# A change to a kernel

A Trainium2 kernel in Tile for eight cores. Each change is traced through the code before it is run; then its result is given, and at the end why.

## The inputs

From the reference program:

~~~python
kernel_name = 'mk_flamingo_gated_d1_seqx_r2_9a6f6f'
~~~

The reference program's inputs, by name, type and shape, before any split over the cores:

~~~text
x: bfloat16 [4, 1024, 1024]
ctx_1024: bfloat16 [4, 1024, 512]
g_xattn: bfloat16 [1]
g_ffn: bfloat16 [1]
L0_xattn_in_proj_w: bfloat16 [1024, 512]
L0_xattn_conv_w: bfloat16 [1024, 1, 4]
L0_xattn_conv_b: bfloat16 [1024]
L0_xattn_x_proj_w: bfloat16 [64, 1024]
L0_xattn_dt_proj_w: bfloat16 [1024, 32]
L0_xattn_dt_proj_b: bfloat16 [1024]
L0_xattn_A_log: bfloat16 [1024, 16]
L0_xattn_D: bfloat16 [1024]
L0_ffn_router_w: bfloat16 [1024, 16]
L0_ffn_router_b: bfloat16 [16]
L0_ffn_expert_w: bfloat16 [1024, 1024]
L0_ffn_expert_b: bfloat16 [1024]
~~~

## The kernel

This version passes the check below. Parts that the changes do not touch are left out, as marked.

~~~python
from contextlib import ExitStack
from concourse import mybir
import concourse.bass as bass
from concourse.masks import make_identity
F = mybir.dt.float32
B = mybir.dt.bfloat16
A = mybir.AluOpType
ACT = mybir.ActivationFunctionType
AX = mybir.AxisListType
G = [list(range(8))]
LAG = 2
LEAD = 3
DVE_PRODUCTS = (6, 11, 17, 43, 63)
CHUNKS = ((0, 256), (256, 512), (768, 256))
def input_shard_spec():
    bt = ("core_b", "hbm")
    return {
        "ctx_1024": (bt, None, None),
        "L0_xattn_in_proj_w": ("core_a", None),
        "L0_xattn_conv_w": ("core_a", None, None),
        "L0_xattn_conv_b": ("core_a",),
        "L0_xattn_x_proj_w": (None, "core_a"),
# ... lines 23 to 27 left out
class Queue:
    def __init__(self, eng, order, behind):
        self.eng, self.order, self.behind, self.prev = eng, order, behind, None
    def __getattr__(self, name):
        call = getattr(self.eng, name)
        def issue(*args, **kw):
            one = call(*args, **kw)
            if self.order[0]:
                if self.prev is not None:
                    self.behind(one, self.prev)
                self.prev = one
            return one
        return issue
def kernel(tc, ins, outs):
    nc = tc.nc
    order = [False]
    def behind(one, two):
        info = mybir.DependencyInfo(mybir.DependencyClass.NoSync, mybir.DependencyReason.DATA)
        tc.add_manual_dep(one.ins, two.ins.name, info, reason="queue order")
    V, S, PE, PL = (Queue(e, order, behind) for e in (nc.vector, nc.scalar, nc.tensor, nc.gpsimd))
    out = outs[0]
    x = ins["x"]
    NTT = 4
    pid_sp = nc.sync.partition_id()
    pid_v = nc.vector.partition_id()
    with ExitStack() as stack:
        cp = stack.enter_context(tc.sbuf_pool(name="const", bufs=1))
        pp = stack.enter_context(tc.psum_pool(name="ps", bufs=2))
        rot = [0]
        early = [True]
        wide = [("db", "y", "db", "g")]
        count = dict(db=2, y=1, g=1, x1=2)
        def psg(dt=F):
            rot[0] += 1
            k = wide[0][rot[0] % len(wide[0])] if early[0] else "g"
            w = (1024 if k == "db" else 512) * (1 if dt == F else 2)
            if k != "db":
                w = 512
            return pp.tile([128, w], dt, tag=k, name="psg", bufs=count[k])[:, 0:512]
        ident = cp.tile([128, 128], B, name="ident")
        make_identity(nc, ident[:])
        ones = cp.tile([128, 128], B, name="ones")
        V.memset(ones[:], 1.0)
        mhalf = cp.tile([128, 1], F, name="mhalf")
        V.memset(mhalf[:], -0.5)
        slots = [cp.tile([128, 8192], B, name=f"slot{i}") for i in range(4)]
        slot4 = cp.tile([128, 8220], B, name="slot4")
        ctxn = slots[2][:, 0:4096].rearrange("p (a b) -> p a b", a=8)
        ctx_r = ins["ctx_1024"].rearrange("o (t p) c -> p (o t) c", p=128)
        wt = cp.tile([128, 8, 1024], B, name="wt")
# ... lines 78 to 82 left out
        cw = cp.tile([128, 4, 4], B, name="cw")
# ... lines 84 to 86 left out
        alog = cp.tile([128, 4, 16], B, name="alog")
        nc.sync.dma_start(out=alog[:], in_=ins["L0_xattn_A_log"].rearrange("(t p) n -> p t n", p=128))
        cols = cp.tile([128, 3, 4], B, name="cols")
        for i, k in enumerate(("conv_b", "dt_proj_b", "D")):
            nc.sync.dma_start(out=cols[:, i, :], in_=ins["L0_xattn_" + k].rearrange("(t p) -> p t", p=128))
        dpn = cp.tile([128, 4, 32], B, name="dpn")
        nc.sync.dma_start(out=dpn[:], in_=ins["L0_xattn_dt_proj_w"].rearrange("(t p) c -> p t c", p=128))
        gcol = cp.tile([128, 2], B, name="gcol")
# ... lines 95 to 97 left out
        zx = cp.tile([128, 4, 1024], B, name="zx")
        rw = cp.tile([128, 8, 16], B, name="rw")
        r5 = cp.tile([5, 1040], B, name="r5")
        eb5 = slot4[0:5, 5132:6172]
        V.memset(eb5, 0.0)
        sel5 = cp.tile([128, 5], B, name="sel5")
# ... lines 104 to 106 left out
        m5 = cp.tile([128, 2], F, name="m5")
        xt = cp.tile([128, NTT, 1024], B, name="xt")
        x1s = xt
        pff = cp.tile([128, NTT, 1024], B, name="pff")
        colf = cp.tile([128, 3, 4], F, name="colf")
        cwf = cp.tile([128, 4, 4], F, name="cwf")
        PL.tensor_copy(out=cwf[:], in_=cw[:])
        cdg = slots[2][:, 6144:8192].rearrange("p (t k c) -> p t k c", t=4, k=4)
        ddg = cp.tile([128, 4, 128], B, name="ddg")
        gt = cp.tile([128, 2], F, name="gt")
        nA = cp.tile([128, 4, 16], F, name="nA")
        hl = cp.tile([128, 64], F, name="hl")
        ec = cp.tile([128, 4, 16], F, name="ec")
        cr = cp.tile([128, 64], B, name="cr")
        keyS = cp.tile([128, 8, NTT, 2], F, name="keyS")
        grs = cp.tile([128, NTT], F, name="grs")
        rbB = cp.tile([128, 16], B, name="rbB")
        csr = cp.tile([128, 16], F, name="csr")
        rst = cp.tile([128, NTT], F, name="rst")
        ipT = slots[2][:, 4096:6144].rearrange("p (t c) -> p t c", t=4)
        xpT = cp.tile([128, 4, 64], B, name="xpT")
        dpT = cp.tile([32, 512], B, name="dpT")
        gz = zx
        identF = cp.tile([128, 128], F, name="identF")
        par2 = cp.tile([128, 2], F, name="par2")
        thrh = cp.tile([128, 16], F, name="thrh")
        ramp = cp.tile([128, 16], F, name="ramp")
        off = cp.tile([128, 1], F, name="off")
        m1 = cp.tile([128, 128], B, name="m1")
        m1n = cp.tile([128, 128], B, name="m1n")
        mq = cp.tile([128, 128], B, name="mq")
        m2 = cp.tile([128, 128], B, name="m2")
        def search_consts():
            V.tensor_copy(out=identF[:], in_=ident[:])
            V.tensor_reduce(out=par2[:], in_=identF[:].rearrange("p (a b) -> p b a", b=2), axis=AX.X, op=A.add)
            V.tensor_reduce(out=thrh[:], in_=identF[:].rearrange("p (a b) -> p a b", b=8), axis=AX.X, op=A.add)
            for i in range(16):
                V.memset(ramp[:, i:i + 1], i + 1.0)
            V.tensor_tensor(
                out=m1[:].rearrange("p (a g b) -> p a g b", a=16, g=4),
                in0=thrh[:].unsqueeze(2).unsqueeze(3).to_broadcast([128, 16, 4, 2]),
                in1=par2[:].unsqueeze(1).unsqueeze(1).to_broadcast([128, 16, 4, 2]), op=A.mult,
            )
            V.memset(mq[:], 0.25 * 16.0 ** -6)
            V.tensor_scalar(out=m1n[:], in0=m1[:], scalar1=-0.5, scalar2=None, op0=A.mult)
            V.tensor_tensor(out=ramp[:], in0=ramp[:], in1=thrh[:], op=A.mult)
            V.tensor_reduce(out=off[:], in_=ramp[:], axis=AX.X, op=A.add)
            V.tensor_scalar(
                out=m2[:].rearrange("p (a b) -> p a b", b=2), in0=par2[:].unsqueeze(1).to_broadcast([128, 64, 2]),
                scalar1=0.25, scalar2=None, op0=A.mult,
            )
        def ip_transpose(k):
            ps = psg(B)
            for t in range(4):
                PE.transpose(ps[:, t * 128:(t + 1) * 128], ipn[:, t, k * 128:(k + 1) * 128], ident[:])
            V.tensor_copy(out=ipT[:, k, :], in_=ps[:])
        def small_transposes():
            ps = psg(B)
            for t in range(4):
                PE.transpose(ps[:, t * 64:(t + 1) * 64], xpn[:, t * 128:(t + 1) * 128], ident[0:64, 0:64])
            V.tensor_copy(out=xpT[:], in_=ps[:, 0:256].rearrange("p (t e) -> p t e", t=4))
            ps = psg(B)
            for t in range(4):
                PE.transpose(ps[0:32, t * 128:(t + 1) * 128], dpn[:, t, :], ident[:])
            V.tensor_copy(out=dpT[:], in_=ps[0:32, :])
        def conv_diag(t):
            for k in range(4):
                (PL if k > 1 else V).tensor_scalar(out=cdg[:, t, k, :], in0=ident[:], scalar1=cwf[:, t, k:k + 1], scalar2=None, op0=A.mult)
        def skip_diag(t):
            PL.tensor_scalar(out=ddg[:, t, :], in0=ident[:], scalar1=colf[:, 2, t:t + 1], scalar2=None, op0=A.mult)
        def load_z():
            nc.sync.dma_start(out=zx[:], in_=xflat[bass.ds((pid_sp % 4) * 1024 + (pid_sp // 4) * 512, 512), :].rearrange("(t p) c -> p t c", p=128))
            nc.sync.dma_start(out=ctxn[:, 2:8], in_=ctx_r[:, 2:8])
        def load_ffn(st):
            def load(**kw):
                behind(nc.sync.dma_start(**kw), st[0]["cdma"])
# ... lines 183 to 189 left out
            for l0, CH in CHUNKS:
                TOK = CH // 8
# ... lines 192 to 198 left out
        zmv = cp.tile([128, 4, 2], F, name="zmv")
        zst = cp.tile([128, 4, 2, 6], F, name="zst")
        zr = cp.tile([128, 4], F, name="zr")
        zb = cp.tile([128, 4], F, name="zb")
        def gate_stats(t):
            for h in range(2):
                V.bn_stats(out=zst[:, t, h, :], in_=zx[:, t, h * 512:(h + 1) * 512])
            V.bn_aggr(out=zmv[:, t, :], in_=zst[:, t].rearrange("p a b -> p (a b)"))
        def gate_fin():
            V.tensor_scalar(out=zr[:], in0=zmv[:, :, 1], scalar1=1e-5, scalar2=None, op0=A.add)
            PL.tensor_tensor(out=zr[:], in0=zr[:], in1=mhalf[:, 0:1].to_broadcast([128, 4]), op=A.pow)
        def gate_fin2():
            V.scalar_tensor_tensor(out=zb[:], in0=zmv[:, :, 0], scalar=-1.0, in1=zr[:], op0=A.mult, op1=A.mult)
        def ffn_consts():
            self = {}
            V.tensor_copy(out=m5[:, 0:1], in_=ident[:, 4:5])
            V.tensor_scalar(out=m5[:, 1:2], in0=m5[:, 0:1], scalar1=-1.0, scalar2=1.0, op0=A.mult, op1=A.add)
            hi = slot4[0:5, 7196:7708]
            lo = slot4[0:5, 6172:7196].bitcast(F)
            for o, n, src in ((0, 512, wt[:, :, 0:512]), (512, 512, wt[:, :, 512:1024]), (1024, 16, rw[:])):
                def mm(n=n, src=src):
                    self["ps"] = ps = psg()
                    for k in range(8):
                        PE.matmul(ps[0:5, 0:n], sel5[:], src[:, k, :], start=(k == 0), stop=(k == 7))
                def fix(o=o, n=n):
                    ps = self["ps"]
                    V.tensor_copy(out=hi[:, 0:n], in_=ps[0:5, 0:n])
                    V.tensor_tensor(out=lo[:, 0:n], in0=ps[0:5, 0:n], in1=hi[:, 0:n], op=A.subtract)
                    V.scalar_tensor_tensor(out=hi[:, 0:n], in0=hi[:, 0:n], scalar=m5[0:5, 1:2], in1=eb5[:, o:o + n], op0=A.mult, op1=A.add)
                    V.scalar_tensor_tensor(out=r5[:, o:o + n], in0=lo[:, 0:n], scalar=m5[0:5, 0:1], in1=hi[:, 0:n], op0=A.mult, op1=A.add)
                yield mm, fix
            def csum():
                ps = psg()
                for k in range(8):
                    PE.matmul(ps[:, 0:16], ones[:], rw[:, k, :], start=(k == 0), stop=(k == 7))
                S.copy(csr[:], ps[:, 0:16])
            yield csum, lambda: None
        tp = stack.enter_context(tc.sbuf_pool(name="tp", bufs=1))
        gx, gp = [None] * NTT, [None] * NTT
        sent = []
        def share(dst, src):
            with tc.collective(replica_groups=G, shared_outs=[dst], sems=1, stream=f"g{len(sent)}") as cc:
                inc = cc.remote_dma_broadcast_einops(dst, src, remote_sem=cc.sems[0], repeat="R p d -> S p R d")
                cc.wait_inc(cc.sems[0], inc, acquire=[dst])
                behind(cc.triggers[0], PL.prev)
                if sent:
                    behind(cc.triggers[0], sent[-1])
                sent.append(cc.triggers[0])
        with tc.sbuf_pool(name="ch", bufs=1) as q:
            st = [dict() for _ in CHUNKS]
            xcar = q.tile([128, 4, 3], B, name="xcar")
            def heat(n):
                for i in range(n):
                    PE.matmul(hot[0][:], ident[:], wt[:, i % 2, 0:512], start=True, stop=True)
            hot = [None]
            def prologue(c):
                l0, CH = CHUNKS[c]
                LB = CH // 128
                d = st[c]
                par = c % 2
                CM = 512
# ... lines 260 to 263 left out
                else:
                    u = q.tile([128, 4, CH], B, name=f"u{par}")
# ... lines 266 to 268 left out
                def evac(o, i):
                    if early[0] and ev[0] > 3:
                        V.tensor_copy(out=o, in_=i)
                    else:
                        S.copy(o, i)
                    ev[0] += 1
                def head():
                    if c == 0:
                        V.memset(xr[:, :, 0:3], 0.0)
                    else:
                        S.copy(xr[:, :, 0:3], xcar[:])
                def tr(k):
                    ps = psg(B)
                    for lb in range(LB):
                        PE.transpose(ps[:, lb * 128:(lb + 1) * 128], ctxn[:, l0 // 128 + lb, k * 128:(k + 1) * 128], ident[:])
                    evac(ctxT[:, k, 0:CH], ps[:, 0:CH])
                def ip(t):
                    ipm(t)
                    ipe(t)
                def ipe(t):
                    evac(xr[:, t, 3:3 + CH], d.pop(f"ip{t}")[:, 0:CH])
                def ipm(t):
                    d[f"ip{t}"] = ps = psg()
                    for k in range(4):
                        PE.matmul(ps[:, 0:CH], ipT[:, k, t * 128:(t + 1) * 128], ctxT[:, k, 0:CH], start=(k == 0), stop=(k == 3))
                def group(mm, func, outs_, col, t0=0, n=2):
                    ps = d.setdefault("ps", {})
                    def bank(t):
                        if CH == 256:
                            if t % 2 == 0:
                                ps["b"] = pp.tile([128, 512], F, tag="x1", name="one", bufs=2)
                            return ps["b"][:, t % 2 * 256:t % 2 * 256 + 256]
                        k, n = (("x1", 2), ("x1", 2), ("g", 1), ("x1", 2))[t]
                        return pp.tile([128, 512], F, tag=k, name="one", bufs=n)[:]
                    def act(t):
                        return S.activation(outs_[t], ps[t], func, bias=colf[:, col, t:t + 1])
                    first = 2 if CH == 512 else 3
                    for t in range(t0, t0 + n):
                        ps[t] = bank(t)
                        m = mm(ps[t], t)
                        if t == first:
                            info = mybir.DependencyInfo(mybir.DependencyClass.Sync, mybir.DependencyReason.DATA)
                            tc.add_manual_dep(act(0).ins, m.ins.name, info, reason="one table load for the four")
                        if t >= first:
                            for u_ in range(1 if t == first else t, t + 1):
                                act(u_)
                def conv(t0, n=2):
                    def mm(o, t):
                        for k in range(4):
                            m = PE.matmul(o, cdg[:, t, k, :], xr[:, t, k:k + CH], start=(k == 0), stop=(k == 3))
                        return m
                    group(mm, ACT.Silu, [u[:, t, :] for t in range(4)], 0, t0, n)
                def gates():
                    for t in range(4):
                        S.activation(gz[:, t, l0:l0 + CH], zx[:, t, l0:l0 + CH], ACT.Silu, scale=zr[:, t:t + 1], bias=zb[:, t:t + 1])
                def xproj():
                    S.copy(xcar[:], xr[:, :, CH:CH + 3])
                    ps = psg()
                    for t in range(4):
                        PE.matmul(ps[0:64, 0:CH], xpT[:, t, :], u[:, t, :], start=(t == 0), stop=(t == 3))
                    xdp = q.tile([64, CH], B, name=f"xdp{par}")
                    S.copy(xdp[:], ps[0:64, 0:CH])
                    d["xdp"] = xdp
                def ag():
                    xdp = d["xdp"]
                    xda = pff[0:64].rearrange("p a b -> p (a b)")[:, (1024 if c == 2 else 0):][:, 0:8 * CH].rearrange("p (r f) -> p r f", r=8)
                    with tc.collective(replica_groups=G, shared_outs=[xda], sems=1, stream=f"s{c}") as cc:
                        inc = cc.remote_dma_broadcast_einops(xda, xdp[:], remote_sem=cc.sems[0], repeat="R p f -> S p R f")
                        cc.wait_inc(cc.sems[0], inc, acquire=[xda])
                        if order[0]:
                            behind(cc.triggers[0], PL.prev)
                    d["xda"] = xda
                def xdsum():
                    xda = d["xda"]
                    xd = q.tile([64, CH], B, name=f"xd{par}")
                    pr = pid_v % 4
                    V.tensor_tensor(
                        out=xd[:],
                        in0=xda[:, bass.ds(pr, 1), :].rearrange("p o f -> p (o f)"),
                        in1=xda[:, bass.ds(pr + 4, 1), :].rearrange("p o f -> p (o f)"),
                        op=A.add,
                    )
                    d["xd"] = xd
                    cdr = nc.dram_tensor(f"cdr{c}", [16, CH], B)
                    nc.sync.dma_start(out=cdr[:, :], in_=xd[48:64, :])
                    BT = q.tile([128, LB, 16], B, name=f"BT{par}")
                    d["BT"] = BT
                    ps = psg(B)
                    for lb in range(LB):
                        PE.transpose(ps[:, lb * 16:(lb + 1) * 16], xd[32:48, lb * 128:(lb + 1) * 128], ident[32:48, 32:48])
                    S.copy(BT[:], ps[:, 0:LB * 16].rearrange("p (a b) -> p a b", a=LB))
                    d["dg"], d["cb"], d["du"] = [], [], []
                    for g in range(4):
                        if par:
                            cb = slots[1][:, g * 2048:(g + 1) * 2048].rearrange("p (a b) -> p a b", a=4)
                        else:
                            cb = q.tile([128, 4, CH], B, name=f"Cb{par}{g}")[:]
# ... lines 366 to 373 left out
                    else:
                        d["dt"] = q.tile([128, 4, CH], F, name=f"dt{par}")
                        d["duT"] = q.tile([128, LB, 512], B, name=f"duT{par}")
                def dgb(g):
                    if par:
                        dg = slots[0][:, g * 2048:(g + 1) * 2048].rearrange("p (a b c) -> p a b c", a=LB, b=4)
                    else:
                        dg = q.tile([128, LB, 4, 128], B, name=f"dg{par}{g}")[:]
                    PL.affine_select(
                        out=dg,
                        in_=d["BT"][:, :, 4 * g:4 * g + 4].unsqueeze(3).to_broadcast([128, LB, 4, 128]),
                        pattern=[[0, LB], [0, 4], [1, 128]], compare_op=A.is_equal, fill=0.0, base=0, channel_multiplier=-1,
                    )
                    d["dg"].append(dg)
                def dtp(part=None):
                    def mm(o, t):
                        return PE.matmul(o, dpT[:, t * 128:(t + 1) * 128], d["xd"][0:32, :], start=True, stop=True)
                    for t0, n in ((0, 3), (3, 1)):
                        if part is None or part == n:
                            group(mm, ACT.Softplus, [d["dt"][:, t, :] for t in range(4)], 1, t0, n)
                    if c and part != 3:
                        for t in range(4):
                            S.activation(ec[:, t, :], nA[:, t, :], ACT.Exp, scale=d["dt"][:, t, 0:1])
                def dup(t):
                    du = slot4[:, 4108 + t % 2 * CM:4108 + t % 2 * CM + CM]
                    V.tensor_tensor(out=du[:, 0:CH], in0=d["dt"][:, t, :], in1=u[:, t, :], op=A.mult)
                    (PL if c else V).memset(d["dt"][:, t, 0:1], 1e25)
                    d["du"].append(du)
                def duTp(t):
                    du = d["du"][t]
                    ps = psg(B)
                    for lb in range(LB):
                        PE.transpose(ps[:, lb * 128:(lb + 1) * 128], du[:, lb * 128:(lb + 1) * 128], ident[:])
                    (S.copy if c else V.tensor_copy)(d["duT"][:, :, t * 128:(t + 1) * 128], ps[:, 0:CH].rearrange("p (a b) -> p a b", a=LB))
                P = dict(head=head, conv0=lambda: conv(0), conv1=lambda: conv(2), dtA=lambda: dtp(3), dtB=lambda: dtp(1), gates=gates, xproj=xproj, ag=ag, xdsum=xdsum, dtp=dtp)
                for k in range(4):
# ... lines 410 to 418 left out
            def unit_exp(k):
                e = units[k]
                if e["c"] and e["n0"] == 0:
                    i = e["t"] * 16
                    PL.tensor_tensor(out=cr[:, i:i + 16], in0=ec[:, e["t"], :], in1=hl[:, i:i + 16], op=A.mult)
                e["dA"] = q.tile([128, e["NS"], e["CH"]], F, tag="dA", name="dA", bufs=LEAD + 1)
                for s in range(e["NS"]):
                    n = e["n0"] + s
                    S.activation(e["dA"][:, s, :], st[e["c"]]["dt"][:, e["t"], :], ACT.Exp, scale=nA[:, e["t"], n:n + 1])
            def unit_db(k):
                e = units[k]
                CH, t, d = e["CH"], e["t"], st[e["c"]]
                e["db"] = db = pp.tile([128, 1024], F, tag="db", name="db", bufs=2)
                for s in range(e["NS"]):
                    n = e["n0"] + s
                    o = s * CH
                    for lb in range(CH // 128):
                        add = e["c"] and lb == 0
                        PE.matmul(db[:, o + lb * 128:o + (lb + 1) * 128], d["duT"][:, lb, t * 128:(t + 1) * 128], d["dg"][n // 4][:, lb, n % 4, :], start=True, stop=not add)
                        if add:
                            PE.matmul(db[:, o:o + 1], ident[:], cr[:, t * 16 + n:t * 16 + n + 1], start=False, stop=True)
            def unit_scan(k):
                e = units[k]
                c, t, n0, NS, CH = e["c"], e["t"], e["n0"], e["NS"], e["CH"]
                h = q.tile([128, NS, CH], B, tag="h", name="h", bufs=4)
                w = CH if k == 0 else NS * CH
                for o in range(0, NS * CH, w):
                    V.tensor_tensor_scan(
                        out=h[:].rearrange("p s l -> p (s l)")[:, o:o + w], data0=e["dA"][:].rearrange("p s l -> p (s l)")[:, o:o + w],
                        data1=e["db"][:, o:o + w], initial=0.0, op0=A.mult, op1=A.add,
                    )
                e["pr"] = q.tile([128, NS, CH], B, tag="pr", name="pr", bufs=LAG + 3)
                (V if k in DVE_PRODUCTS else PL).tensor_tensor(out=e["pr"][:], in0=h[:], in1=st[c]["cb"][n0 // 4][:, n0 % 4:n0 % 4 + NS, :], op=A.mult)
                e["h"] = h
                if c == 0:
                    carry(k, PL.tensor_copy)
            def carry(k, copy):
                e = units[k]
                i = e["t"] * 16 + e["n0"]
                copy(hl[:, i:i + e["NS"]], e["h"][:, :, e["CH"] - 1])
            def unit_sum(k):
                e = units[k]
                c, t, n0, NS, CH, l0, d = e["c"], e["t"], e["n0"], e["NS"], e["CH"], e["l0"], st[e["c"]]
                TOK = CH // 8
                if n0 == 0:
                    d["yps"] = pp.tile([128, 512], F, tag="y", name="yps", bufs=1)
                    if t == 0:
                        d["yg"] = tp.tile([128, 8, 4, TOK], B, name=f"yg{c % 2}")
                yps, yg = d["yps"], d["yg"]
                for s in range(NS):
                    PE.matmul(yps[:, 0:CH], ident[:], e["pr"][:, s, :], start=(n0 == 0 and s == 0), stop=False)
                if n0 + NS < 16:
                    return
                PE.matmul(yps[:, 0:CH], ddg[:, t, :], d["u"][:, t, :], start=False, stop=True)
                def ywrite():
                    V.scalar_tensor_tensor(
                        out=yg[:, :, t, :], in0=yps[:, 0:CH].rearrange("p (s l) -> p s l", s=8), scalar=gt[:, 0:1],
                        in1=gz[:, t, l0:l0 + CH].rearrange("p (s l) -> p s l", s=8), op0=A.mult, op1=A.mult,
                    )
                    if t == 3:
                        return exchange
                def exchange():
                    rc = tp.tile([128, 4, 8, TOK], B, name=f"rc{c % 2}")
                    with tc.collective(replica_groups=G, shared_outs=[rc[:]], sems=1, stream=f"t{c}") as cc:
                        inc = cc.remote_dma_broadcast_einops(rc[:], yg[:], remote_sem=cc.sems[0], rearrange="R p S t l -> S p t R l")
                        cc.wait_inc(cc.sems[0], inc, acquire=[rc[:]])
                        behind(cc.triggers[0], PL.prev)
                    sent.append(cc.triggers[0])
                    d["rc"] = rc
                return ywrite
            def run_scan(fillers, before):
# ... lines 490 to 495 left out
                for k in range(n + LAG + 1):
# ... lines 497 to 502 left out
                    if k + LEAD < n:
                        unit_exp(k + LEAD)
                    if 2 <= k < n and units[k - 2]["c"] == 1:
                        carry(k - 2, S.copy)
                    if k < n:
                        unit_scan(k)
                    if later:
                        swap = later()
                        later = None
                        if swap and k >= n:
                            swap = swap()
                    if LAG <= k < n + LAG:
# ... lines 515 to 517 left out
            def tail(c):
                l0, CH = CHUNKS[c]
                TOK = CH // 8
                NB = 128 // TOK
                d = st[c]
                jbase = sum(k // 256 for _, k in CHUNKS[:c])
                pieces = []
                def resid(j, hh):
                    jj = jbase + j
                    if c < 2:
                        open_x1(j, hh)
                    e = d[j]
                    rcv = d["rc"][:].rearrange("p t R l -> p t (R l)")
                    o = e["x1"][hh][:]
                    for k in range(4):
                        PE.matmul(o[:, k * 128:(k + 1) * 128], rcv[:, k, (hh * 4 + j * NB) * TOK:(hh * 4 + j * NB) * TOK + 128], ident[:], start=False, stop=(k == 3))
                    if c < 2:
                        keep(j, hh)
                def keep(j, hh):
                    jj = jbase + j
                    S.copy(x1s[:, jj, hh * 512:(hh + 1) * 512], d[j]["x1"][hh][:])
                def open_x1(j, hh):
                    jj = jbase + j
                    e = d.setdefault(j, {})
                    if hh == 0:
                        e["x1"] = [pp.tile([128, 512], F, tag="x1", name="x1", bufs=2) for _ in range(2)]
                        e["sb"] = tp.tile([128, 2, 6], F, name="sb", bufs=2)
                    PE.matmul(e["x1"][hh][:], ident[:], xt[:, jj, hh * 512:(hh + 1) * 512], start=True, stop=False)
                def addT(j):
                    x1T = d[j]["x1T"][:].rearrange("p (h t) x -> p h t x", h=2)
                    V.tensor_tensor(out=x1T, in0=x1T, in1=d["rc"][:].rearrange("p t (h b) l -> p h t (b l)", h=2), op=A.add)
                def moments(j, hh):
                    e = d[j]
                    V.bn_stats(out=e["sb"][:, hh, :], in_=e["x1"][hh][:])
                def stats(j):
                    jj = jbase + j
                    e = d[j]
                    mv = tp.tile([128, 2], F, name="mv", bufs=2)
                    V.bn_aggr(out=mv[:], in_=e["sb"][:].rearrange("p a b -> p (a b)"))
                    f2 = tp.tile([128, 2], F, name="f2", bufs=2)
                    ve = tp.tile([128, 1], F, name="ve", bufs=2)
                    s5 = tp.tile([128, 5], B, name="s5", bufs=2)
                    V.tensor_scalar(out=ve[:], in0=mv[:, 1:2], scalar1=1e-5, scalar2=None, op0=A.add)
                    PL.tensor_tensor(out=rst[:, jj:jj + 1], in0=ve[:], in1=mhalf[:], op=A.pow)
                    e["x"] = mv, f2, ve, s5
                def stats2(j):
                    jj = jbase + j
                    e = d[j]
                    mv, f2, ve, s5 = e["x"]
                    V.tensor_tensor(out=grs[:, jj:jj + 1], in0=rst[:, jj:jj + 1], in1=gt[:, 1:2], op=A.mult)
                    V.tensor_scalar(out=f2[:, 0:1], in0=mv[:, 0:1], scalar1=-1.0, scalar2=None, op0=A.mult)
                    V.tensor_tensor(out=f2[:, 1:2], in0=ve[:], in1=rst[:, jj:jj + 1], op=A.mult)
                    V.tensor_copy(out=s5[:, 0:2], in_=f2[:])
                    V.tensor_tensor(out=s5[:, 2:4], in0=f2[:], in1=s5[:, 0:2], op=A.subtract)
                    V.tensor_copy(out=s5[:, 4:5], in_=s5[:, 0:1])
                    e["s5"] = s5
                def tokT(j, qq):
                    jj = jbase + j
                    e = d.setdefault(j, {})
                    if qq == 0:
                        e["x1T"] = tp.tile([128, 8, 128], B, name="x1T", bufs=2)
                    ps = psg(B)
                    for k in range(4):
                        PE.transpose(ps[:, k * 128:(k + 1) * 128], x1s[:, jj, (qq * 4 + k) * 128:(qq * 4 + k + 1) * 128], ident[:])
                    S.copy(e["x1T"][:, qq * 4:qq * 4 + 4, :].rearrange("p a b -> p (a b)"), ps[:])
                def statT(j):
                    e = d[j]
                    ps = psg(B)
                    PE.transpose(ps[0:5, 0:128], e["s5"][:], ident[:])
                    sT = tp.tile([5, 128], B, name="sT", bufs=2)
                    e["sT"] = sT
                    S.copy(sT[:], ps[0:5, 0:128])
                def logits(j):
                    e = d[j]
                    lg = psg() if early[0] else pp.tile([128, 512], F, tag="x1", name="lg", bufs=2)
                    e["lg"] = lg
                    for k in range(8):
                        PE.matmul(lg[:, 0:16], e["x1T"][:, k, :], rw[:, k, :], start=(k == 0), stop=(c == 2 and k == 7))
                    if c < 2:
                        PE.matmul(lg[:, 0:16], e["sT"][:], r5[:, 1024:1040], start=False, stop=True)
                def soft(j):
# ... lines 599 to 601 left out
                    mx = tp.tile([128, 1], F, name="mx", bufs=2)
                    if c == 2:
                        ls = tp.tile([128, 16], F, name="ls")
                        ex = tp.tile([128, 16], F, name="ex", bufs=2)
                        sm = tp.tile([128, 1], F, name="sm", bufs=2)
                        f2 = e["x"][1]
                        V.tensor_scalar(out=f2[:, 0:1], in0=e["x"][0][:, 0:1], scalar1=-1.0, scalar2=None, op0=A.mult)
                        V.scalar_tensor_tensor(out=ls[:], in0=csr[:], scalar=f2[:, 0:1], in1=lg[:, 0:16], op0=A.mult, op1=A.add)
                        V.scalar_tensor_tensor(out=ls[:], in0=ls[:], scalar=rst[:, jj:jj + 1], in1=rbB[:], op0=A.mult, op1=A.add)
                        V.tensor_reduce(out=mx[:], in_=ls[:], axis=AX.X, op=A.max, negate=True)
                        S.activation(ex[:], ls[:], ACT.Exp, bias=mx[:], accum_out=sm[:, 0:1])
# ... lines 613 to 616 left out
                    ex = tp.tile([128, 16], F, name="ex", bufs=2)
                    sm = tp.tile([128, 1], F, name="sm", bufs=2)
                    S.activation(ex[:], lg[:, 0:16], ACT.Exp, bias=mx[:], scale=rst[:, jj:jj + 1], accum_out=sm[:, 0:1])
                    e["y"] = ex, sm
                def keys(j):
                    jj = jbase + j
                    ex, sm = d[j]["y"]
                    rs = tp.tile([128, 1], F, name="rs", bufs=2)
                    V.reciprocal(out=rs[:], in_=sm[:, 0:1])
                    V.tensor_scalar(out=keyS[:, :, jj, :], in0=ex[:].rearrange("p (s e) -> p s e", e=2), scalar1=rs[:], scalar2=None, op0=A.mult)
                def expert(j, hh, part):
                    jj = jbase + j
                    e = d[j]
                    if part == (4 if c == 2 and hh else 0):
                        e["ef"] = psg() if c == 2 and hh == 0 else pp.tile([128, 512], F, tag="y" if early[0] else "x1", name="ef", bufs=1 if early[0] else 2)
                    o = e["ef"][:]
                    for k in range(part * 2, min(8, part * 2 + 2)):
                        PE.matmul(o, e["x1T"][:, k, :], wt[:, k, hh * 512:(hh + 1) * 512], start=(k == 0 and not (c == 2 and hh)), stop=(k == 7 and c == 2 and hh == 1))
                    if part == 4 or part == 3 and c < 2:
                        first = c == 2 and hh == 1
                        PE.matmul(o, e["sT"][:], r5[:, hh * 512:(hh + 1) * 512], start=first, stop=not first)
                        if c < 2:
                            scaled(j, hh)
                def scaled(j, hh):
                    jj = jbase + j
                    S.activation(pff[:, jj, hh * 512:(hh + 1) * 512], d[j]["ef"][:], ACT.Copy, scale=grs[:, jj:jj + 1])
                T = {}
                for j in range(CH // 256):
                    for name, f in (("resA", lambda j: resid(j, 0)), ("resB", lambda j: resid(j, 1)), ("xA", lambda j: open_x1(j, 0)), ("xB", lambda j: open_x1(j, 1)),
                                    ("add", addT), ("cpA", lambda j: keep(j, 0)), ("cpB", lambda j: keep(j, 1)), ("evA", lambda j: scaled(j, 0)), ("evB", lambda j: scaled(j, 1)), ("bnA", lambda j: moments(j, 0)),
                                    ("bnB", lambda j: moments(j, 1)), ("st", stats), ("sv", stats2), ("tkA", lambda j: tokT(j, 0)),
                                    ("tkB", lambda j: tokT(j, 1)), ("sT", statT), ("lg", logits), ("sm", soft), ("key", keys)):
                        T[f"{name}{j}"] = lambda f=f, j=j: f(j)
# ... lines 650 to 655 left out
            dum = tp.tile([128, 2], F, name="dum")
            V.memset(dum[:, 0:1], 0.0)
            def table(func):
                S.activation(dum[:, 1:2], dum[:, 0:1], func)
            table(ACT.Exp)
            load_z()
            P = prologue(0)
# ... lines 663 to 672 left out
            V.tensor_copy(out=colf[:], in_=cols[:])
            PL.tensor_scalar(out=nA[:], in0=nA[:], scalar1=-1.0, scalar2=None, op0=A.mult)
            P["conv0"]()
            small_transposes()
            P["conv1"]()
            hot[0] = pp.tile([128, 512], F, tag="g", name="hot", bufs=1)
# ... lines 679 to 690 left out
            table(ACT.Softplus)
            heat(4)
            P1["im0"]()
            P1["im1"]()
# ... lines 695 to 709 left out
            P["duT1"]()
            early[0] = False
            load_ffn(st)
            P2 = prologue(2)
            T0, T1, T2 = tail(0), tail(1), tail(2)
            fill = {}
            def plan(P, steps):
                for k, v in steps.items():
                    fill.setdefault(k, []).extend(P[n] for n in v.split())
            plan(P, {0: "dup2 duT2", 1: "dup3 duT3"})
            plan(P1, {0: "c0", 1: "c1", 2: "c2", 5: "xproj", 6: "ag", 8: "xdsum dgb0", 9: "dtA", 10: "dup0 dup1", 11: "duT0 duT1",
                      12: "dup2 dup3 dgb1", 13: "duT2 duT3", 16: "dgb2", 18: "dgb3", 19: "gates"})
            before = {3: [P1["c3"], P["gates"]], 10: [P1["dtB"]]}
            for i, f in enumerate(ffn_consts()):
                plan({"mm": f[0], "fix": f[1]}, {17 + 2 * i: "mm", 19 + 2 * i: "fix"})
            plan(T0, {22: "resA0", 23: "resB0 bnA0", 24: "bnB0 tkA0", 25: "tkB0 st0 x0.0", 26: "x1.0", 27: "sv0 x2.0", 28: "sT0 x3.0",
                      29: "lg0 x4.0", 30: "sm0 x5.0", 31: "x6.0", 32: "key0 x7.0"})
            plan(P2, {24: "head tr0", 25: "tr1", 26: "tr2", 27: "tr3", 28: "ip0", 29: "ip1", 30: "ip2", 31: "ip3", 33: "conv0", 34: "conv1",
                      36: "xproj", 38: "ag", 40: "xdsum", 41: "dtp dgb0",
                      43: "dup0 dup1 dgb1", 44: "duT0", 45: "duT1 dup2 dup3 dgb2", 46: "duT2", 47: "duT3 dgb3", 50: "gates"})
            plan(T1, {53: "resA0 resB0", 54: "bnA0 bnB0 st0 tkA0 tkB0", 55: "resA1 resB1 sv0", 56: "bnA1 bnB1 st1 sT0 tkA1",
                      57: "tkB1 lg0 sv1 x0.0 x1.0", 58: "sm0 sT1 x2.0 x3.0", 59: "key0 lg1 x4.0 x5.0", 60: "sm1 x6.0 x7.0",
                      61: "key1 x0.1 x1.1", 62: "x2.1 x3.1"})
            def send(jj, what, part=slice(0, 1024)):
                k = ("x", "p").index(what)
                if jj < 2 or (jj, k) == (2, 0):
                    dst = (slot4 if jj == 2 else slots[2 * jj + k])[:, 0:8192].rearrange("p (r d) -> p r d", r=8)
                else:
                    dst = (gx, gp)[k][jj]
                    if dst is None:
                        dst = tk.tile([128, 8, 1024], B, name=f"g{what}{jj}")[:]
                (gx, gp)[k][jj] = dst
                share(dst[:, :, part], (x1s, pff)[k][:, jj, part])
            plan(T2, {61: "tkA0", 62: "tkB0"})
            fill.setdefault(50, []).append(lambda: send(0, "x"))
            fill.setdefault(51, []).append(lambda: send(0, "p"))
            fill.setdefault(57, []).append(lambda: send(1, "x"))
            fill.setdefault(59, []).append(lambda: send(2, "x"))
            fill.setdefault(61, []).append(lambda: send(1, "p"))
            run_scan(fill, before)
            early[0] = True
            wide[0] = ("db", "g", "db")
        tk = stack.enter_context(tc.sbuf_pool(name="tk", bufs=1))
        search_consts()
        T2["xA0"]()
        T2["xB0"]()
        for i in range(4, 7):
            T1[f"x{i}.1"]()
        for n in "add0 resA0 resB0 bnA0 cpA0 bnB0 cpB0 lg0 st0".split():
            T2[n]()
        T1["x7.1"]()
        for n in "sm0 key0".split():
            T2[n]()
        vals = tk.tile([128, 8, 64], F, name="vals")
        with tc.collective(replica_groups=G, shared_outs=[vals[:]], sems=1, stream="k") as cc:
            inc = cc.remote_dma_broadcast_einops(vals[:], keyS[:].rearrange("p s t e -> p (s t e)"), remote_sem=cc.sems[0], repeat="R p f -> S p R f")
            cc.wait_inc(cc.sems[0], inc, acquire=[vals[:]])
            behind(cc.triggers[0], sent[-1])
            sent.append(cc.triggers[0])
        send(2, "p")
        send(3, "x")
        for n in "x0.0 x1.0 x2.0 x3.0 sv0".split():
            T2[n]()
        hot[0] = psg()
        T2["sT0"]()
        T2["fA0"]()
        T2["evA0"]()
        send(3, "p", slice(0, 512))
        heat(1)
        late = [T2[n] for n in "x4.0 x5.0 x6.0 x7.0".split()]
        flat = zx[:].rearrange("p a b -> p (a b)").bitcast(F)
        kp = []
        for h in range(2):
            ps = pp.tile([128, 512], F, tag="x1", name="kp", bufs=2)
# ... lines 784 to 786 left out
            for r in range(4):
                PE.matmul(ps[:, r * 128:(r + 1) * 128], own[:, r].rearrange("p a b -> p (a b)"), identF[:], start=True, stop=True)
        T2["fB0"]()
        steps = [16.0 ** -(i + 1) for i in range(6)] + [0.0]
        thr = tk.tile([128, 1], F, name="thr", bufs=2)
        V.tensor_scalar(out=thr[:], in0=off[:], scalar1=steps[0], scalar2=None, op0=A.mult)
        for it in range(6):
            last = it == 5
            cnt = tk.tile([128, 1], B, name="cnt", bufs=2)
            sgn = tk.tile([128, 1], B, name="sgn", bufs=2)
            with nc.allow_low_precision(reason="the engines sum in float32, and bf16 holds these integers exactly"):
                V.tensor_scalar(out=zx[:, 0, 0:512], in0=kp[0][:], scalar1=thr[:], scalar2=-256.0, op0=A.is_ge, op1=A.add, accum_out=cnt[:])
                S.activation(zx[:, 1, 0:512], kp[1][:], ACT.Sign, bias=thr[:], scale=-1.0, accum_out=sgn[:])
            base = tk.tile([128, 1], F, name="base", bufs=2)
            V.scalar_tensor_tensor(out=base[:], in0=off[:], scalar=steps[it + 1] - steps[it], in1=thr[:], op0=A.mult, op1=A.add)
            tot = psg()
            if last:
                both = pp.tile([128, 512], F, tag="y", name="both", bufs=1)
                baseb = tk.tile([128, 128], F, name="baseb")
                V.tensor_copy(out=baseb[:], in_=base[:].to_broadcast([128, 128]))
                PE.matmul(both[:, 0:2], baseb[:], identF[:, 0:2], start=True, stop=False)
            PE.matmul(tot[:, 0:1], m1[:], cnt[:], start=True, stop=False)
            PE.matmul(tot[:, 0:1], m1n[:], sgn[:], start=False, stop=True)
            if last:
                break
            ind = tk.tile([128, 1], B, name="ind", bufs=2)
            V.tensor_scalar(out=ind[:], in0=tot[:, 0:1], scalar1=255.5 - 8 * 256, scalar2=steps[it], op0=A.is_ge, op1=A.mult)
            dl = psg()
            PE.matmul(dl[:, 0:1], m2[:], ind[:], start=True, stop=True)
            thr = tk.tile([128, 1], F, name="thr", bufs=2)
            V.tensor_tensor(out=thr[:], in0=dl[:, 0:1], in1=base[:], op=A.add)
            if late:
                late.pop(0)()
        T2["evB0"]()
        ind2 = tk.tile([128, 2], B, name="ind2")
        V.scalar_tensor_tensor(out=ind2[:], in0=tot[:, 0:1].to_broadcast([128, 2]), scalar=255.5 - 8 * 256, in1=par2[:], op0=A.is_ge, op1=A.mult)
        PE.matmul(both[:, 0:2], mq[:], ind2[:], start=False, stop=True)
        thrm = tk.tile([128, 2], F, name="thrm")
        V.tensor_copy(out=thrm[:], in_=both[:, 0:2])
        thra = tk.tile([128, 8, 2], F, name="thra")
        with tc.collective(replica_groups=G, shared_outs=[thra[:]], sems=1, stream="k") as cc:
            inc = cc.remote_dma_broadcast_einops(thra[:], thrm[:], remote_sem=cc.sems[0], repeat="R p e -> S p R e")
            cc.wait_inc(cc.sems[0], inc, acquire=[thra[:]])
            behind(cc.triggers[0], sent[-1])
            sent.append(cc.triggers[0])
        send(3, "p", slice(512, 1024))
        wall = tk.tile([128, NTT, 8], F, name="wall")
        vv = vals[:].rearrange("p r (s t e) -> p t r s e", s=8, t=NTT)
        def weights(t, r0=0, n=8):
            sel = tk.tile([128, n, 8, 2], F, name=f"sel{n}", bufs=2)
            V.tensor_tensor(out=sel[:], in0=vv[:, t, r0:r0 + n], in1=thra[:].unsqueeze(1).to_broadcast([128, n, 8, 2]), op=A.is_ge)
            V.tensor_tensor(out=sel[:], in0=sel[:], in1=vv[:, t, r0:r0 + n], op=A.mult)
            V.tensor_reduce(out=wall[:, t, r0:r0 + n], in_=sel[:].rearrange("p r s e -> p r (s e)"), axis=AX.X, op=A.add)
        jobs = []
        jj = 0
        for l0, CH in CHUNKS:
            TOK = CH // 8
            NB = 128 // TOK
            for j in range(CH // 256):
                for r in range(8):
                    jobs.append((jj, r, out[j * NB:(j + 1) * NB, l0 + r * TOK:l0 + (r + 1) * TOK, :]))
                jj += 1
        def diag(i):
            jj, r, _ = jobs[i]
            if i % 4 in (1, 3):
                dws[i] = tk.tile([128, 128], B, name="dw", bufs=3)
                V.tensor_scalar(out=dws[i][:], in0=ident[:], scalar1=wall[:, jj, r:r + 1], scalar2=None, op0=A.mult)
        dws = {}
        hot[0] = psg()
        heat(6)
        wide[0] = ("db", "y", "x1", "db", "g", "x1")
        weights(0, 0, 4)
        diag(1)
        diag(3)
        for i, (jj, r, dst) in enumerate(jobs):
            if i % 8 == 6 and jj + 1 < NTT:
                weights(jj + 1)
            if i == 0:
                for hh in range(2):
                    c = slice(hh * 512, hh * 512 + 512)
                    V.scalar_tensor_tensor(out=gx[0][:, 0, c], in0=gp[0][:, 0, c], scalar=wall[:, 0, 0:1], in1=gx[0][:, 0, c], op0=A.mult, op1=A.add)
                    nc.sync.dma_start(out=dst[:, :, c], in_=gx[0][:, 0, c])
                continue
            if i == 2:
                weights(0, 4, 4)
            if 4 <= i + 2 < len(jobs):
                diag(i + 2)
            xo, po, w = gx[jj][:, r, :], gp[jj][:, r, :], wall[:, jj, r:r + 1]
            if i in dws:
                for hh in range(2):
                    ps = psg()
                    PE.matmul(ps[:], ident[:], xo[:, hh * 512:(hh + 1) * 512], start=True, stop=False)
                    PE.matmul(ps[:], dws[i][:], po[:, hh * 512:(hh + 1) * 512], start=False, stop=True)
                    S.copy(xo[:, hh * 512:(hh + 1) * 512], ps[:])
            else:
                (PL if i % 4 == 2 else V).tensor_scalar(out=po, in0=po, scalar1=w, scalar2=0.0, op0=A.mult, op1=A.add)
                V.tensor_tensor(out=xo, in0=xo, in1=po, op=A.add)
            nc.sync.dma_start(out=dst, in_=xo)
        order[0] = False
~~~

## The check

Each version is built for the chip and then run in the instruction-level simulator with its race detector on. The run must end, and the outputs must be finite and agree with the reference within bounds. A version can fail by a data race, a semaphore race, a deadlock, NaN or inf, wrong values, a read of memory that it has not written, or a refusal by the build. The simulator fills memory that was never written with NaN and refuses most reads of bytes that still belong to an earlier tile. Tile gives a tile its slot at its first write; tiles of one tag take their slots in the order in which the code first writes them, while other ready work may be reordered; a deadlock over slots is found when the kernel is built.

## Change 1, to the kernel above

~~~diff
--- before.py
+++ after.py
@@ -545,7 +545,9 @@
                     PE.matmul(e["x1"][hh][:], ident[:], xt[:, jj, hh * 512:(hh + 1) * 512], start=True, stop=False)
                 def addT(j):
                     x1T = d[j]["x1T"][:].rearrange("p (h t) x -> p h t x", h=2)
-                    V.tensor_tensor(out=x1T, in0=x1T, in1=d["rc"][:].rearrange("p t (h b) l -> p h t (b l)", h=2), op=A.add)
+                    rcT = d["rc"][:].rearrange("p t (h b) l -> p h t (b l)", h=2)
+                    for h, eng in ((1, PL), (0, V)):
+                        eng.tensor_tensor(out=x1T[:, h], in0=x1T[:, h], in1=rcT[:, h], op=A.add)
                 def moments(j, hh):
                     e = d[j]
                     V.bn_stats(out=e["sb"][:, hh, :], in_=e["x1"][hh][:])
@@ -575,7 +577,7 @@
                     jj = jbase + j
                     e = d.setdefault(j, {})
                     if qq == 0:
-                        e["x1T"] = tp.tile([128, 8, 128], B, name="x1T", bufs=2)
+                        e["x1T"] = tp.tile([128, 8, 128], B, name="x1T", bufs=2) if c < 2 else st[1]["rc"][:].rearrange("p t r l -> p (t r l)")[:, 0:1024].rearrange("p (k t) -> p k t", k=8)
                     ps = psg(B)
                     for k in range(4):
                         PE.transpose(ps[:, k * 128:(k + 1) * 128], x1s[:, jj, (qq * 4 + k) * 128:(qq * 4 + k + 1) * 128], ident[:])
@@ -628,7 +630,7 @@
                     jj = jbase + j
                     e = d[j]
                     if part == (4 if c == 2 and hh else 0):
-                        e["ef"] = psg() if c == 2 and hh == 0 else pp.tile([128, 512], F, tag="y" if early[0] else "x1", name="ef", bufs=1 if early[0] else 2)
+                        e["ef"] = psg() if c == 2 and hh == 0 else pp.tile([128, 512], F, tag="g", name="ef", bufs=1) if c == 1 and j and not hh else pp.tile([128, 512], F, tag="y" if early[0] else "x1", name="ef", bufs=1 if early[0] else 2)
                     o = e["ef"][:]
                     for k in range(part * 2, min(8, part * 2 + 2)):
                         PE.matmul(o, e["x1T"][:, k, :], wt[:, k, hh * 512:(hh + 1) * 512], start=(k == 0 and not (c == 2 and hh)), stop=(k == 7 and c == 2 and hh == 1))
@@ -729,7 +731,7 @@
                       43: "dup0 dup1 dgb1", 44: "duT0", 45: "duT1 dup2 dup3 dgb2", 46: "duT2", 47: "duT3 dgb3", 50: "gates"})
             plan(T1, {53: "resA0 resB0", 54: "bnA0 bnB0 st0 tkA0 tkB0", 55: "resA1 resB1 sv0", 56: "bnA1 bnB1 st1 sT0 tkA1",
                       57: "tkB1 lg0 sv1 x0.0 x1.0", 58: "sm0 sT1 x2.0 x3.0", 59: "key0 lg1 x4.0 x5.0", 60: "sm1 x6.0 x7.0",
-                      61: "key1 x0.1 x1.1", 62: "x2.1 x3.1"})
+                      61: "key1 x0.1 x1.1"})
             def send(jj, what, part=slice(0, 1024)):
                 k = ("x", "p").index(what)
                 if jj < 2 or (jj, k) == (2, 0):
@@ -740,7 +742,7 @@
                         dst = tk.tile([128, 8, 1024], B, name=f"g{what}{jj}")[:]
                 (gx, gp)[k][jj] = dst
                 share(dst[:, :, part], (x1s, pff)[k][:, jj, part])
-            plan(T2, {61: "tkA0", 62: "tkB0"})
+            plan(T2, {59: "tkA0", 60: "tkB0"})
             fill.setdefault(50, []).append(lambda: send(0, "x"))
             fill.setdefault(51, []).append(lambda: send(0, "p"))
             fill.setdefault(57, []).append(lambda: send(1, "x"))
@@ -753,13 +755,15 @@
         search_consts()
         T2["xA0"]()
         T2["xB0"]()
-        for i in range(4, 7):
+        for i in range(2, 5):
             T1[f"x{i}.1"]()
         for n in "add0 resA0 resB0 bnA0 cpA0 bnB0 cpB0 lg0 st0".split():
             T2[n]()
-        T1["x7.1"]()
+        T1["x5.1"]()
+        T1["x6.1"]()
         for n in "sm0 key0".split():
             T2[n]()
+        T1["x7.1"]()
         vals = tk.tile([128, 8, 64], F, name="vals")
         with tc.collective(replica_groups=G, shared_outs=[vals[:]], sems=1, stream="k") as cc:
             inc = cc.remote_dma_broadcast_einops(vals[:], keyS[:].rearrange("p s t e -> p (s t e)"), remote_sem=cc.sems[0], repeat="R p f -> S p R f")
@@ -817,6 +821,7 @@
             V.tensor_tensor(out=thr[:], in0=dl[:, 0:1], in1=base[:], op=A.add)
             if late:
                 late.pop(0)()
+            heat(2 if it < 4 else 4)
         T2["evB0"]()
         ind2 = tk.tile([128, 2], B, name="ind2")
         V.scalar_tensor_tensor(out=ind2[:], in0=tot[:, 0:1].to_broadcast([128, 2]), scalar=255.5 - 8 * 256, in1=par2[:], op0=A.is_ge, op1=A.mult)
@@ -852,12 +857,10 @@
                 dws[i] = tk.tile([128, 128], B, name="dw", bufs=3)
                 V.tensor_scalar(out=dws[i][:], in0=ident[:], scalar1=wall[:, jj, r:r + 1], scalar2=None, op0=A.mult)
         dws = {}
-        hot[0] = psg()
-        heat(6)
+        heat(3)
         wide[0] = ("db", "y", "x1", "db", "g", "x1")
         weights(0, 0, 4)
         diag(1)
-        diag(3)
         for i, (jj, r, dst) in enumerate(jobs):
             if i % 8 == 6 and jj + 1 < NTT:
                 weights(jj + 1)
@@ -866,8 +869,9 @@
                     c = slice(hh * 512, hh * 512 + 512)
                     V.scalar_tensor_tensor(out=gx[0][:, 0, c], in0=gp[0][:, 0, c], scalar=wall[:, 0, 0:1], in1=gx[0][:, 0, c], op0=A.mult, op1=A.add)
                     nc.sync.dma_start(out=dst[:, :, c], in_=gx[0][:, 0, c])
+                diag(3)
                 continue
-            if i == 2:
+            if i == 3:
                 weights(0, 4, 4)
             if 4 <= i + 2 < len(jobs):
                 diag(i + 2)
~~~

### Trace

1. The diff, hunk by hunk.
 - `addT`: one add on V becomes two, half h=1 on PL and half h=0 on V; buffers x1T and rc.
 - `tokT`: for c == 2, x1T is no longer a tile of tag x1T but a view of the first 1024 elements of `st[1]["rc"]`.
 - `expert`: for c == 1, j = 1, hh = 0 the accumulator takes PSUM tag "g" (one slot) instead of "x1".
 - Fill 62 of T1 loses x2.1 and x3.1; T2's tkA0 and tkB0 move to 59 and 60.
 - After the scan, x2.1 to x4.1 run before add0, x5.1 and x6.1 after st0, x7.1 after key0.
 - The search loop gains `heat(2 if it < 4 else 4)`. The later `hot[0] = psg()` goes and heat(6) becomes heat(3).
 - diag(3) moves into job 0; weights(0, 4, 4) moves from i == 2 to i == 3.

2. Legality and shape of the split add. For c = 2, CH = 256 and TOK = 32, so rc is [128, 4, 8, 32]; `"p t (h b) l -> p h t (b l)"` with h=2 gives [128, 2, 4, 128]. x1T [128, 8, 128] becomes [128, 2, 4, 128]. Each half is [128, 4, 128] on both sides, bf16 in SBUF, with both inputs starting at partition 0. The Trainium skill bars GpSimd from PSUM, which no operand here uses, and describes a `TENSOR_TENSOR` add on it, so PL may run this add. The halves are disjoint: k = 4..7 on PL, k = 0..3 on V.

3. Do readers of x1T wait for both adds? lg0 and the expert matmuls are on PE, and `e["x1T"][:, k, :]` touches both halves; Tile orders tracked accesses of one tensor across engines. PL's add needs rc of chunk 2, whose trigger is queued earlier (`behind(cc.triggers[0], PL.prev)` in `exchange`, before the scan ends). Nothing that PL does afterwards feeds that arrival, so there is no cycle.

4. The view on rc1. For c = 1, TOK = 64, so rc is 4·8·64 = 2048 elements per partition; 1024 are taken and split as k=8 by 128. Is it set before fill 59? Chunk 1 is the second set of units: with 1024-wide db, c0 has 16, c1 has 32 and c2 has 16, 64 in all. Its last sum (unit 47) falls at k = 49 and the exchange follows; resA0 of T1 reads `d["rc"]` at 53 already. The key exists.

5. Who still reads rc1 when T2's tokT overwrites it? The printed readers are resid of T1: resA0 resB0 at 53, resA1 resB1 at 55. `addT` appears in the plan only for T2. S.copy at 59 writes after those PE reads, in the same tile, so a write-after-read wait arises. Remote writes into rc1 end before `cc.wait_inc(cc.sems[0], inc, acquire=[rc[:]])` lets resid read, and no later collective targets tag rc1, since c = 2 uses rc0. The add thus reads rc0 and updates rc1: no alias.

6. Source of the moved tokT: jbase for c = 2 is 1 + 2 = 3, so it reads xt[:, 3], the loaded input. The overwrite by `keep` (cpA0, cpB0) comes after the scan. At 59 and 60 early is False, so psg gives "g", freed by the S.copy. Its neighbours lg1 and x4.0 use x1. Nothing stalls.

7. Tag "g" held by T1's ef from x0.1 (fill 61) to scaled in x3.1. Would any other "g" tile be wanted between? The earlier user tkB0 is at 60. Fill 62 is empty of psg in the printed plans; unit_db uses "db", unit_sum "y". run_scan is partly left out, so its inner lines are not judged. After it, xA0 and xB0 take x1, search_consts takes no PSUM, then x2.1 and x3.1 finish and evacuate. lg0, the next psg call, follows them.

8. Tag x1: lg0, ef(j0, hh0), lg1 and ef(j0, hh1) of T1 alternate over two slots; sm1 and x7.0 at 60 free both before xA0 takes its pair. Tag y: x4.1 takes it after the last yps, whose reader `ywrite` is on V; it is held to x7.1, now after key0. fB0 takes y later. send(2, "p") needs pff[:, 2], and x7.1 precedes it. Those tags close in trace order.

9. The dangerous place: hot[0] now lives through the search. PE issue is chained, so if a tot or dl needed hot's only slot, it would wait for a heat queued behind it: a deadlock. The tag hangs on rot.
 Count of psg calls before hot:
 - per chunk, tr 4, ipm 4, xproj 1, xdsum 1, duTp 4 = 14, times 3 = 42;
 - ip_transpose 4, small_transposes 2, ffn_consts 4;
 - T0: tkA, tkB, sT = 3; T1: 6; their logits use x1 with early False;
 - T2: tkA, tkB, lg0, x0.0 = 4.
 That is 65. The main sequence has omitted lines, assumed to call only these functions once each.
 hot is call 66; 66 % 3 = 0, and `wide[0] = ("db", "g", "db")` gives "db", which has two slots.

10. Run with that phase. lg0 is 64 → g, free after x3.1. x0.0's ef is 65 → db; hot 66 → db; sT0 67 → g. evA0 frees ef's db slot. tot0 68 → db; dl0 69 → db, which needs tot0's release by ind, and dl0 needs ind anyway. tot1 70 → g, dl1 71 → db after thr read dl0. tot2 72 db, dl2 73 g, tot3 74 db, dl3 75 db, tot4 76 g, dl4 77 db, tot5 78 db after thr read dl4. Only one db is needed at once besides hot. No cycle.

11. Does heat damage anything? It writes hot's first bank with start=True; the Trainium skill says that clears written bits over that bank and those quadrants only. Open groups (ef in y, both in y later) are in other banks, and a tot pair is not split by heat. hot has no reader. wt was loaded for the experts and is not written then. `both` waits for evB0 on S, which depends on nothing from `both`; heat at it = 4 (four matmuls) precedes it harmlessly.

12. The final jobs. hot's last access, heat(3), precedes the psg calls starting at 79 with the six-way wide; 79 % 6 = 1 → y, freed by the thrm copy. The two x1 kp tiles were last read at it 5. Each ps is drained by S.copy before reuse matters. The removed psg only shifts the rotation.

13. Job order: diag(1) precedes the loop, diag(3) runs in i = 0 before `continue`; both read wall[:, 0, 1] and [3], written by weights(0, 0, 4). At i = 1, 4 <= 3 is false. At i = 2, diag(4) does nothing since 4 % 4 = 0. At i = 3 weights(0, 4, 4) runs before diag(5), which reads wall[:, 0, 5]. Job 4 reads its weight afterwards. At i = 5, diag(7) is covered too. dw holds at most 1, 3 and 5 across three slots; no gap.

14. Weighing: no fault was found. The riskiest new access is heat into a hot tile that outlives tot and dl; the count putting it in "db" closes it, and if omitted lines shifted the phase to "g", a build deadlock would come first. Next is the x1T view on rc1, closed by resA1 resB1 at 55 before tkA0 at 59. The forecast is a pass.

Verdict before the run: it passes the check (chance of passing: 83 in 100).

### Result

The version passed the check.

## Why change 1 passed

A near version deadlocked:

~~~text
concourse.bass_interp.DeadlockException: Deadlock detected!
Tile x1_2622 (needed by I-2625, InstMatmult from kernel.py::34) is waiting for a slot of tag 'x1' (without tag= or offset=, a tile's tag is its name) of pool 'ps' (bufs=2); all of that tag's slots are held by ef_2529, x1_2621.
If the tiles on a line above must be live at the same time, raise bufs= for their tag or give some of them another tag.
Core 0, ins I-2626, InstMatmult from kernel.py::34 deadlocked waiting for instruction I-2625, InstMatmult from kernel.py::34 to start in instruction I-2626
[cut]
~~~

From that version to this one:

~~~diff
--- before.py
+++ after.py
@@ -578,5 +578,5 @@
                     e = d.setdefault(j, {})
                     if qq == 0:
-                        e["x1T"] = tp.tile([128, 8, 128], B, name="x1T", bufs=2)
+                        e["x1T"] = tp.tile([128, 8, 128], B, name="x1T", bufs=2) if c < 2 else st[1]["rc"][:].rearrange("p t r l -> p (t r l)")[:, 0:1024].rearrange("p (k t) -> p k t", k=8)
                     ps = psg(B)
                     for k in range(4):
@@ -631,5 +631,5 @@
                     e = d[j]
                     if part == (4 if c == 2 and hh else 0):
-                        e["ef"] = psg() if c == 2 and hh == 0 else pp.tile([128, 512], F, tag="y" if early[0] else "x1", name="ef", bufs=1 if early[0] else 2)
+                        e["ef"] = psg() if c == 2 and hh == 0 else pp.tile([128, 512], F, tag="g", name="ef", bufs=1) if c == 1 and j and not hh else pp.tile([128, 512], F, tag="y" if early[0] else "x1", name="ef", bufs=1 if early[0] else 2)
                     o = e["ef"][:]
                     for k in range(part * 2, min(8, part * 2 + 2)):
@@ -743,5 +743,5 @@
                 (gx, gp)[k][jj] = dst
                 share(dst[:, :, part], (x1s, pff)[k][:, jj, part])
-            plan(T2, {60: "tkA0", 61: "tkB0"})
+            plan(T2, {59: "tkA0", 60: "tkB0"})
             fill.setdefault(50, []).append(lambda: send(0, "x"))
             fill.setdefault(51, []).append(lambda: send(0, "p"))
@@ -806,5 +806,4 @@
             tot = psg()
             if last:
-                heat(4)
                 both = pp.tile([128, 512], F, tag="y", name="both", bufs=1)
                 baseb = tk.tile([128, 128], F, name="baseb")
@@ -823,4 +822,5 @@
             if late:
                 late.pop(0)()
+            heat(2 if it < 4 else 4)
         T2["evB0"]()
         ind2 = tk.tile([128, 2], B, name="ind2")
~~~

The riskiest place is T1's first expert half for j = 1. The change removes `62: "x2.1 x3.1"`, so the accumulator opened by x0.1 at fill 61 stays live past the scan, until `scaled` in x3.1. Before that, `T2["xA0"]()` and `T2["xB0"]()` each write one of a pair of x1 tiles, and tag x1 has `bufs=2`.

In the near version that accumulator had tag x1. The message shows it: `x1_2622` finds both slots held by `ef_2529` and `x1_2621`. By the printed plan these are x0.1's accumulator, the only `ef` still open there (x7.0 at fill 60 evacuates the one before), and xA0's tile; `open_x1` makes the pair in one list, which fits the numbers 2621 and 2622, so I-2625 is xB0's matmul. x2.1 and x3.1, which would free the slot, are queued on PE behind it, since `Queue` chains each call to the previous one while `order[0]` is set; the message shows I-2626 waiting for I-2625 to start.

`tag="g"` under `c == 1 and j and not hh` leaves xA0 and xB0 both x1 slots. Tag g has one slot, so no other g tile may be first written between x0.1 and x3.1. `plan(T2, {59: "tkA0", 60: "tkB0"})` ensures that as far as the printed plans go; tkB0 at 61, after x0.1, would have asked for the held slot (not run).

In the kernel before the change, x2.1 and x3.1 at 62 freed x1 before xA0. The deciding rule, that a live tile keeps its tag's slot while PE issues in chained order, comes from the code and the message.

On a chip. No chip run of this version is shown, and a pass in the simulator leaves that open.

The trace in hindsight. Steps 7 and 8 decided it: ef holds g from x0.1 to x3.1 with tkB0 already done at 60, and x1 is free when xA0 takes its pair. The trace did not say that keeping ef on x1 would deadlock; the near run adds that. Recounted: 65 `psg` calls before `hot`, call 66 gives "db", call 79 gives "y", and there are 16 + 32 + 16 = 64 units. Step 9 rested on left-out lines for one call per function, and step 7 left `run_scan`'s inner lines unjudged. The pass settles the build-time doubt over g and over `hot`'s slot.

To carry over. When part of a PSUM accumulation is moved later in a chained queue, count the slots of its tag against every tile first written before its evacuation; after a tag change, do the same for the new tag.
